# A change to a kernel

A Trainium2 kernel in raw Bass. Each change is traced through the code before it is run; then its result is given, and at the end why.

## The inputs

From the reference program:

~~~python
kernel_name = 'mk_adaln_attn_ffn_d1_seqx_r8_91f478'
~~~

The reference program's inputs, by name, type and shape:

~~~text
x: float32 [128, 32, 512]
cond_128: float32 [128, 128]
fside_S_0: float32 [32]
L0_cond_weight: float32 [32, 8, 9]
L0_cond_c_weight: float32 [32, 128]
L0_attn_q_codes: int32 [512, 4096]
L0_attn_q_scales: float32 [4, 4096]
L0_attn_k_codes: int32 [512, 1024]
L0_attn_k_scales: float32 [4, 1024]
L0_attn_v_codes: int32 [512, 1024]
L0_attn_v_scales: float32 [4, 1024]
L0_attn_o_codes: int32 [4096, 512]
L0_attn_o_scales: float32 [32, 512]
L0_cond2_W0: float32 [128, 128]
L0_cond2_b0: float32 [128]
L0_cond2_W1: float32 [128, 128]
L0_cond2_b1: float32 [128]
L0_cond2_W2: float32 [128, 8]
L0_cond2_b2: float32 [8]
L0_cond2_weight: float32 [8, 32, 32, 1]
L0_cond2_bias_k: float32 [8, 32]
L0_ffn_base_W: float32 [512, 512]
L0_ffn_gate_W: float32 [28, 512]
L0_ffn_lora_A: float32 [28, 8, 512]
L0_ffn_lora_B: float32 [28, 512, 8]
~~~

## The kernel

This version passes the check below. Parts that the changes do not touch are left out, as marked.

~~~python
from contextlib import ExitStack
import concourse.bass as bass
from concourse import mybir
F32 = mybir.dt.float32
F16 = mybir.dt.float16
BF16 = mybir.dt.bfloat16
I32 = mybir.dt.int32
U32 = mybir.dt.uint32
ALU = mybir.AluOpType
ACT = mybir.ActivationFunctionType
AX = mybir.AxisListType
P = 128
B, S, D = 128, 32, 512
TOKENS = B * S
TILES = TOKENS // P
TB = P // S
KT = D // P
CHUNK = 512
CHUNKS = TOKENS // CHUNK
# ... lines 20 to 26 stand in the diff
LT = LB + TAPS - 1
XTILES = 8
WKV, WQ, WO = 2 * KT * HD, KT * RF * HD, RF * D
WCODES = WKV + WQ + WO
PIECE = 1024
PIECES = WCODES // PIECE
FSCALE = 64.0
TINY = 1e-12
SM_SCALE = float(HD) ** -0.5
EXPERTS, RANK, LORA = 28, 8, 2.0
ER = EXPERTS * RANK
EH = ER // 2
GL = EXPERTS + ER
COND_K = 8
PASSES = ((0, 0), (0, 1), (1, 0))
class Rows:
    def __init__(self, nc):
        def dram(name, shape, dt=F16):
            return nc.dram_tensor(name, shape, dt, kind="Internal").ap()
        self.aggb = dram("aggb_rows", [B, S], F32)
        self.aggw = dram("aggw_rows", [B, 2, S * S])
# ... lines 48 to 54 stand in the diff
        banks = ctx.enter_context(nc.psum_tensor("banks", [P, 8, 512], F32))
        bank = [banks[:, n] for n in range(8)]
        accT = ctx.enter_context(nc.sbuf_tensor("accT", [P, NT, TOKENS], F32))
        hT = ctx.enter_context(nc.sbuf_tensor("hT", [P, CHUNKS, KT, 2, CHUNK], F16))
# ... lines 59 to 62 left out
class HeadWeights:
    def __init__(self, nc, c):
        def sb(name, shape, dt=F32):
            return c.enter_context(nc.sbuf_tensor(name, shape, dt))
        def sem(name):
            return c.enter_context(nc.semaphore(name))
        self.kv = sb("w_kv", [P, 2, WKV], F16)
# ... lines 70 to 76 stand in the diff
        self.rope_k = sb("rope_k", [P, 2, 2, S])
        self.cos2 = sb("cos2", [P, S])
        self.sin2 = sb("sin2", [P, S])
        self.mask_b = sb("mask_b", [P, CT * RF, S], BF16)
        self.ident = sb("ident", [P, P])
# ... lines 82 to 96 stand in the diff
        self.wait_piece(pool, g, 0)
        pool.tensor_scalar(self.kv[:, g % 2], self.codes[:, 0], -8.0, 1.0, ALU.add, ALU.mult).then_inc(self.piece_done, 1)
    def make_qo(self, pool, g, j):
        self.wait_piece(pool, g, j)
        dst = self.q[:, g % 2, (j - 1) * PIECE:j * PIECE] if j < 3 else self.o[:, g % 2, (j - 3) * PIECE:(j - 2) * PIECE]
        return pool.tensor_scalar(dst, self.codes[:, j % 2], -8.0, 1.0, ALU.add, ALU.mult).then_inc(self.piece_done, 1)
    def make_rope(self, pool, g):
        last_q = self.scales[:, g, 0:RF, KT - 1:KT].broadcast_to([P, RF, S])
        last_k = self.scales[:, g, K_ROW, KT - 1:KT].broadcast_to([P, S])
        for which, t in enumerate((self.cos2, self.sin2)):
            pool.tensor_tensor(self.rope_q[:, g % 2, which], t[:].unsqueeze(1).broadcast_to([P, RF, S]), last_q, ALU.mult)
            ins = pool.tensor_tensor(self.rope_k[:, g % 2, which], t[:], last_k, ALU.mult)
        return ins
def prepare_and_convolve(nc, c, a, bank, accT, hT, w, rows):
    def sb(name, shape, dt=F32):
        return c.enter_context(nc.sbuf_tensor(name, shape, dt))
    def sem(name):
        return c.enter_context(nc.semaphore(name))
    def sems(name, n):
        return [sem(f"{name}{m}") for m in range(n)]
    UNITS = KT * CGROUPS
    BLOCKS = P // LB
    HALF = P // 2
    xT = accT[:].rearrange("p n t -> p (n t)").rearrange("p (k g j b) -> p k g j b", k=KT, g=CGROUPS, j=BLOCKS)
    band = sb("band", [P, CGROUPS, CG, LT])
    h_f = sb("h_f", [P, 2, CG, P])
# ... lines 123 to 132 stand in the diff
    att = sb("att", [P, COND_K])
    att_T = sb("att_T", [COND_K, B])
    stat = sb("stat", [P, 4])
    agg_sb = sb("agg_sb", [P, S * S + S])
# ... lines 137 to 146 stand in the diff
    params_loaded = sem("params_loaded")
    kern_loaded = sem("kern_loaded")
    ident_loaded = sem("ident_loaded")
    band_loaded = sem("band_loaded")
    x_loaded = [sems(f"x_loaded{k}", CGROUPS) for k in range(KT)]
# ... lines 152 to 167 left out
    f_loaded = sems("f_loaded", 2)
    f_hi = sem("f_hi")
# ... lines 170 to 179 stand in the diff
    hT_hi = sem("hT_hi")
    hT_ready = sem("hT_ready")
# ... lines 182 to 195 left out
    def _(sp):
# ... lines 197 to 209 left out
        for dst, src in ((w.scales, a["scales"]), (w.cos2, a["cos2"]), (w.sin2, a["sin2"]), (mask_f, a["mask"])):
# ... lines 211 to 219 left out
        def store_f(m):
            _, dst, parts, cols = f_pieces[m]
# ... lines 222 to 233 left out
            load_f(j)
        for m in range(PIECES - 2, len(f_pieces)):
# ... lines 236 to 245 stand in the diff
    def _(pe):
        def conv(n):
# ... lines 248 to 258 left out
            for j in range(4):
                lo, hi = max(LB * j - PAD, 0), min(LB * j - PAD + LT, HALF)
                m0 = lo - (LB * j - PAD)
                pe.matmul(out[:, :, lo:hi], xT[:, k, g, j0 + j], band[:, g, :, m0:m0 + hi - lo], start=j == 0, stop=False,
                          skip_group_check=True)
# ... lines 264 to 273 left out
        def turn(t):
            u, half = t // 2, t % 2
            if t == 0:
                pe.wait_ge(ident_loaded, 16)
            pe.wait_ge(h_added, 2 * u + 2)
            if t >= 3:
                pe.wait_ge(hT_ready, t - 2)
            for s in range(4):
                mm = pe.transpose(bank[3 + t % 3][:, s * P:(s + 1) * P], h_f[:, u % 2, 4 * half + s], w.ident[:])
            mm.then_inc(hT_psum, 1)
# ... lines 284 to 301 left out
        for n in range(2 * UNITS):
# ... lines 303 to 308 left out
            if n in (4, 5):
# ... lines 310 to 312 left out
                m = n - 4
                pe.matmul(bank[7 - m], att_T[:], kern[:, 512 * m:512 * (m + 1)], start=True, stop=True).then_inc(agg_psum, 1)
# ... lines 315 to 323 stand in the diff
    def _(dve):
        def add_ctx(n):
# ... lines 326 to 350 left out
        def tables(m):
# ... lines 352 to 361 left out
            elif m == 4:
                dve.wait_ge(scale_step, 2)
                dve.tensor_tensor(w.scales[:], w.scales[:], w.ratios[:], ALU.add).then_inc(scale_step, 1)
            elif m < 5 + NKV // 2:
                dve.wait_ge(scale_step, 3)
                heads = slice(2 * (m - 5), 2 * (m - 4))
                dve.reciprocal(recips[:, heads], w.scales[:, heads]).then_inc(scale_step, 1)
# ... lines 369 to 390 stand in the diff
            dve.scalar_tensor_tensor(out=agg_hl[:, 1, cols], in0=agg_sb[:, cols], scalar=FSCALE, in1=agg_hl[:, 0, cols],
                                     op0=ALU.mult, op1=ALU.subtract).then_inc(agg_low, 1)
        def f_lows(m):
            _, _, parts, cols = f_pieces[m]
# ... lines 395 to 402 left out
        for n in range(2 * UNITS):
# ... lines 404 to 409 left out
            if n in (5, 6):
                m = n - 5
                dve.wait_ge(agg_psum, m + 1)
                dve.tensor_copy(agg_sb[:, 512 * m:512 * (m + 1)], bank[7 - m]).then_inc(agg_done, 1)
            if n == 7:
                dve.wait_ge(agg_psum, 3)
# ... lines 416 to 426 stand in the diff
                f_lows((n - 13) // 2)
        for t in range(2 * UNITS - 3, 2 * UNITS):
# ... lines 429 to 431 left out
        for n, (bias, src) in enumerate(((b0, bank[7]), (b1, bank[6]))):
# ... lines 433 to 456 left out
def attention_and_ffn(nc, c, a, banks, accT, hT, w, rows, out):
    def sb(name, shape, dt=F32):
        return c.enter_context(nc.sbuf_tensor(name, shape, dt))
    def sem(name):
        return c.enter_context(nc.semaphore(name))
    def sems(name, n):
        return [sem(f"{name}{m}") for m in range(n)]
    STEPS = NKV * CHUNKS
    FIRST = (0, 0, 0)
# ... lines 466 to 475 stand in the diff
    stats = sb("stats", [P, 3, CT * RF])
    o_hl = sb("o_hl", [P, 2, RF, CHUNK], F16)
    w_ready = sem("w_ready")
    mixw_zeroed = sem("mixw_zeroed")
    q_psum = sems("q_psum", RF)
# ... lines 481 to 483 left out
    v_psum = sem("v_psum")
    v_scaled = sem("v_scaled")
    scores_psum = sem("scores_psum")
    mask_written = sem("mask_written")
    pv_psum = sems("pv_psum", TB)
    o_psum = sems("o_psum", NT)
    o_scaled = sems("o_scaled", NT)
    k_moved = sem("k_moved")
    k_cos_done = sem("k_cos_done")
    k_sin_done = sem("k_sin_done")
# ... lines 494 to 504 stand in the diff
    exp_done = sem("exp_done")
    sum_done = sem("sum_done")
    inv_done = sem("inv_done")
    probs = sem("probs")
# ... lines 509 to 519 left out
    aggb = hT[:, 4:6].rearrange("p c k a t -> p (c k a t)").bitcast(F32)
    x_f = hT[:, 6:8].rearrange("p c k a t -> p (c k a t)").bitcast(F32).rearrange("p (t d) -> p t d", d=D)
    x_hl = w.q[:, 0].rearrange("p (n h d) -> p n h d", n=2, h=2)
# ... lines 523 to 536 stand in the diff
    mixw_loaded = sem("mixw_loaded")
    aggb_loaded = sem("aggb_loaded")
    iota_loaded = sem("iota_loaded")
    x_loaded = sems("xt_loaded", XTILES)
# ... lines 541 to 562 left out
    s_bank, kv_bank = banks[:, 6], banks[:, 7]
# ... lines 564 to 576 left out
    def at(step):
        return step[0] * CHUNKS + step[1]
# ... lines 579 to 585 left out
    def table(t, parts=slice(0, P)):
# ... lines 587 to 589 left out
    def _(sp):
        def wait_chunk(ch):
# ... lines 592 to 594 left out
            sp.wait_ge(v_psum, KT * (STEPS - CHUNKS + ch + 1))
        x_rows = a["x"].rearrange("(t p) l -> t p l", p=P)
        out_rows = out.rearrange("(t p) l -> t p l", p=P)
        def load_x(t):
            sp.dma_start(tile_of(t), x_rows[t]).then_inc(x_loaded[t % XTILES], 16)
# ... lines 600 to 620 stand in the diff
            g, ch, _ = i
            if g < NKV - 1:
                return
            if ch == 1:
                sp.dma_start(iota[:], a["iota"].partition_broadcast(P)).then_inc(iota_loaded, 16)
# ... lines 626 to 634 left out
            elif ch == 6:
                load_mixw(1)
                wait_chunk(5)
                sp.dma_start(aggb, rows.aggb.rearrange("b s -> (b s)").partition_broadcast(P)).then_inc(aggb_loaded, 16)
        def load_mixw(h):
# ... lines 640 to 662 stand in the diff
        for t in range(TILES - 1):
            store(t)
# ... lines 665 to 672 left out
    def _(pe):
        def project_q(n, tile, kt):
            if kt:
                pe.wait_ge(q_scaled[tile], 3 * at(n) + kt)
# ... lines 677 to 685 stand in the diff
                mm = pe.matmul(banks[:, tile], w.q[:, n[2], kt * RF * HD + tile * HD:kt * RF * HD + (tile + 1) * HD],
                               hT[:, n[1], kt, hp], start=kt == 0 and hp == 0, stop=hp == 1, skip_group_check=True)
            mm.then_inc(q_psum[tile], 1)
        def project_k(n, kt):
            if kt:
                pe.wait_ge(k_scaled, 3 * at(n) + kt)
            else:
                if n[1] == 0 and n[0]:
                    pe.wait_ge(w_ready, n[0])
                if at(n):
                    pe.wait_ge(v_moved, at(n))
            for hp in range(2):
                mm = pe.matmul(kv_bank, w.kv[:, n[2], kt * HD:(kt + 1) * HD], hT[:, n[1], kt, hp],
                               start=kt == 0 and hp == 0, stop=hp == 1, skip_group_check=True)
            mm.then_inc(k_psum, 1)
        def project_v(n, kt):
            if kt:
# ... lines 703 to 717 stand in the diff
            if at(i) == 0:
                pe.matmul(s_bank, w.ident_b[:], w.mask_b[:].rearrange("p n s -> p (n s)"), start=True, stop=False,
                          skip_group_check=True)
            for j in range(CT):
                for b in range(TB):
                    t = j * P + b * S
                    mm = pe.matmul(s_bank[b * S:(b + 1) * S, j * P:(j + 1) * P], k_f[:, 0, t:t + S], q_f[:, :, t:t + S],
                                   start=False, stop=j == CT - 1, skip_group_check=True)
            mm.then_inc(scores_psum, 1)
        def values(p, blocks):
            if blocks[0] == 0:
                if at(p):
# ... lines 730 to 739 stand in the diff
            for j in range(CT):
                for m, (vp, pp) in enumerate(PASSES):
                    for b in blocks:
                        block_rows = slice(b * S, (b + 1) * S)
                        mm = pe.matmul(pv_bank(p, b)[:, j * P:(j + 1) * P], v_hl[block_rows, p[1] % 2, vp, j],
                                       pT_hl[block_rows, pp, j * P:(j + 1) * P], start=j == 0 and m == 0, stop=m == 2, skip_group_check=True)
                        if j == CT - 1 and m == 2:
                            mm.then_inc(pv_psum[b], 1)
        def output(p, tile, h):
            if h:
# ... lines 750 to 756 stand in the diff
            for op in range(2):
                mm = pe.matmul(o_bank(tile), w.o[:, p[2], h * D + tile * P:h * D + (tile + 1) * P], o_hl[:, op, h],
                               start=h == 0 and op == 0, stop=op == 1, skip_group_check=True)
            mm.then_inc(o_psum[tile], 1)
        def transpose_acc(t):
# ... lines 762 to 768 left out
            for k in range(KT):
                mm = pe.transpose(xT_bank[:, k * P:(k + 1) * P], accT[:, k, t * P:(t + 1) * P], w.ident[:])
# ... lines 771 to 829 left out
        def lora_transpose(t):
# ... lines 831 to 835 left out
            for h in range(2):
                mm = pe.transpose(loraT_bank[:, h * P:(h + 1) * P], lora[:, t % 2, h * EH:(h + 1) * EH], w.ident[:])
            mm.then_inc(loraT_psum, 1)
        def lora_out(t):
# ... lines 840 to 842 left out
            for h in range(2):
                for i, (lp, wp) in enumerate(PASSES):
                    mm = pe.matmul(base_bank(t), loraT[:, t % 2, lp, h], lb[:, wp, h], start=False,
                                   stop=h == 1 and i == 2, skip_group_check=True)
            mm.then_inc(ffn_psum, 1)
# ... lines 848 to 923 stand in the diff
        project_k(FIRST, 0)
        project_q(FIRST, 1, 0)
        project_q(FIRST, 0, 1)
# ... lines 927 to 935 left out
        project_q(FIRST, 3, 2)
        project_q(FIRST, 1, 3)
        project_k(FIRST, 3)
# ... lines 939 to 953 stand in the diff
        scores(LAST)
        output(PRIOR, 0, 2)
# ... lines 956 to 1025 left out
    @block.vector
    def _(dve):
# ... lines 1028 to 1039 stand in the diff
        def turn_cos(n, pair):
# ... lines 1041 to 1064 stand in the diff
        def write_mask(i):
            if at(i):
# ... lines 1067 to 1078 left out
        def softmax_T(i):
            dve.wait_ge(probs, at(i) + 1)
            if at(i):
                dve.wait_ge(p_ready, at(i))
            dve.transpose(pT[:], sc[:]).then_inc(probs_T, 1)
        def out_low(p, b):
            dve.wait_ge(out_hi[b], at(p) + 1)
            hi, lo = (o_hl[:, part].rearrange("p h (j b q) -> p b j h q", b=TB, q=S)[:, b] for part in range(2))
            dve.tensor_tensor(lo, pv_bank(p, b).rearrange("p (j h q) -> p j h q", h=RF, q=S), hi, ALU.subtract).then_inc(out_ready[b], 1)
# ... lines 1088 to 1148 left out
        def finish(t):
# ... lines 1150 to 1152 left out
            dve.scalar_tensor_tensor(out=res[:, t % 2], in0=base_bank(t), scalar=1 / FSCALE, in1=tile_of(t),
                                     op0=ALU.mult, op1=ALU.add).then_inc(res_done, 1)
        def body(n, i, p, r):
# ... lines 1156 to 1214 stand in the diff
        scores_T(LAST)
        softmax_max(LAST)
# ... lines 1217 to 1265 left out
        for c in range(2):
# ... lines 1267 to 1269 left out
            dve.scalar_tensor_tensor(out=res[:, t % 2, half(c)], in0=end_bank(c), scalar=1 / FSCALE, in1=tile_of(t)[:, half(c)],
                                     op0=ALU.mult, op1=ALU.add).then_inc(res_done, 1)
    @block.gpsimd
    def _(pool):
        def rotate_k_sin(n):
# ... lines 1275 to 1282 stand in the diff
            ins.then_inc(k_sin_done, 1)
        def rotate_k_cos(n):
            pool.wait_ge(k_sin_done, at(n) + 1)
            pool.tensor_tensor(by_s(k_f[:, 0]), by_s(k_f[:, 0]), table(w.rope_k[:, n[2], 0]), ALU.mult).then_inc(k_cos_done, 1)
        def add_k(n):
# ... lines 1288 to 1299 stand in the diff
                               ALU.subtract).then_inc(shifted, 1)
        def normalize(i):
            pool.wait_ge(inv_done, at(i) + 1)
            pool.tensor_tensor(by_s(sc[:]), by_s(sc[:]), stats[:, 2].unsqueeze(2).broadcast_to([P, CT * RF, S]),
# ... lines 1304 to 1322 stand in the diff
        def dequantize(i):
            g, ch, _ = i
            if g == NKV - 1:
                if ch in (3, 4):
                    for tile in range(RF):
                        pool.wait_ge(q_psum[tile], KT * at(i))
                    pool.wait_ge(k_psum, KT * at(i))
                    pool.wait_ge(v_psum, KT * at(i))
                    pool.memset(part[ch - 1].bitcast(F32), 0.0).then_inc(mixw_zeroed, 1)
                return
            if ch == 0:
                if g:
                    pool.wait_ge(v_psum, KT * CHUNKS * g)
                w.make_kv(pool, g + 1)
            elif 2 <= ch < 6:
                if ch == 2 and g:
                    for tile in range(RF):
                        pool.wait_ge(q_psum[tile], KT * CHUNKS * g)
                if ch == 4 and g:
                    for tile in range(NT):
                        pool.wait_ge(o_psum[tile], RF * CHUNKS * g)
                w.make_qo(pool, g + 1, ch - 1)
            elif ch == 6:
                w.make_rope(pool, g + 1).then_inc(w_ready, 1)
        def x_low(t):
            pool.wait_ge(xs_hi, t + 1)
            pool.tensor_tensor(x_hl[:, t % 2, 1], tile_of(t), x_hl[:, t % 2, 0], ALU.subtract).then_inc(xs_ready, 1)
        def y_low(t):
            pool.wait_ge(y_hi, t + 1)
            pool.tensor_tensor(y_hl[:, t % 2, 1], y_f[:, t % 2], y_hl[:, t % 2, 0], ALU.subtract).then_inc(y_ready, 1)
# ... lines 1353 to 1383 stand in the diff
        p_high(LAST)
# ... lines 1385 to 1392 left out
    def _(act):
# ... lines 1394 to 1399 stand in the diff
                act.wait_ge(scores_psum, at(n))
            act.activation(k_f[:, 0], kv_bank, ACT.Copy).then_inc(k_moved, 1)
        def scale_o(p, tile, h):
            act.wait_ge(o_psum[tile], RF * at(p) + h + 1)
            act.activation(o_bank(tile), o_bank(tile), ACT.Copy, scale=w.ratios[:, p[0], RF + tile, h:h + 1]).then_inc(o_scaled[tile], 1)
        def out_high(p, b):
            act.wait_ge(pv_psum[b], at(p) + 1)
            hi = o_hl[:, 0].rearrange("p h (j b q) -> p b j h q", b=TB, q=S)[:, b]
            act.activation(hi, pv_bank(p, b).rearrange("p (j h q) -> p j h q", h=RF, q=S), ACT.Copy).then_inc(out_hi[b], 1)
# ... lines 1409 to 1414 stand in the diff
        def y_high(t):
            act.wait_ge(y_added, t + 1)
            act.activation(y_hl[:, t % 2, 0], y_f[:, t % 2], ACT.Copy).then_inc(y_hi, 1)
# ... lines 1418 to 1420 left out
        def lora_high(t):
            act.wait_ge(loraT_psum, t + 1)
            act.activation(loraT[:, t % 2, 0], loraT_bank.rearrange("p (h t) -> p h t", h=2), ACT.Copy).then_inc(loraT_hi, 1)
# ... lines 1424 to 1466 stand in the diff
                scale_q(n, 2, 2)
            if p:
                scale_o(p, 2, 2)
# ... lines 1470 to 1475 stand in the diff
        scale_q(FIRST, 0, 1)
        scale_q(FIRST, 2, 0)
        scale_q(FIRST, 1, 1)
        scale_q(FIRST, 0, 2)
        scale_q(FIRST, 3, 1)
        scale_q(FIRST, 1, 2)
        scale_q(FIRST, 2, 1)
        scale_q(FIRST, 3, 2)
# ... lines 1484 to 1496 stand in the diff
        scale_o(PRIOR, 1, 2)
        x_high(1)
        exp(LAST)
# ... lines 1500 to 1545 left out
def kernel(**inputs):
# ... lines 1547 to 1550 left out
    def cols(codes, perm=None):
        n = codes.shape[1] // NKV
        return codes.reshape(KT, P, NKV, n).transpose(2, 1, 0, 3).reshape(NKV, P, KT * n)
    def split_dims(m, heads):
        return m.reshape(m.shape[0], heads, HD // 2, 2).transpose(0, 1, 3, 2).reshape(m.shape[0], -1)
    codes = np.concatenate([
        cols(split_dims(i["L0_attn_k_codes"], NKV)), cols(i["L0_attn_v_codes"]),
        cols(split_dims(i["L0_attn_q_codes"], 32)),
        i["L0_attn_o_codes"].reshape(NKV, RF, P, D).transpose(0, 2, 1, 3).reshape(NKV, P, RF * D)], axis=2)
# ... lines 1560 to 1566 stand in the diff
    band = np.zeros((CG, LB, CGROUPS, CG, LT), np.float32)
    taps = i["L0_cond_weight"].reshape(CGROUPS, CG, CG, TAPS).transpose(2, 0, 1, 3)
    for at in range(LB):
        band[:, at, :, :, at:at + TAPS] = taps[..., ::-1]
    t, s = np.arange(S)[:, None], np.arange(S)[None, :]
    arrays = {
        "x": i["x"].reshape(TOKENS, D),
        "xT": i["x"].reshape(B, CGROUPS, CG, KT, P // LB, LB).transpose(2, 5, 3, 1, 4, 0).reshape(P, KT, CGROUPS, P // LB, B),
        "band": band.reshape(P, CGROUPS, CG, LT),
        "params": np.concatenate([
# ... lines 1577 to 1584 stand in the diff
        "scales": scales,
        "base_T": i["L0_ffn_base_W"].T.reshape(KT, P, D).transpose(1, 0, 2),
# ... lines 1587 to 1593 left out
        "mask": np.tile(np.where(t > s, np.float32(-1e30), np.float32(0)), (TB, 1)),
# ... lines 1595 to 1603 left out
~~~

## The check

Each version is built for the chip and then run in the instruction-level simulator with its race detector on. The run must end, and the outputs must be finite and agree with the reference within bounds. A version can fail by a data race, a semaphore race, a deadlock, NaN or inf, wrong values, a read of memory that it has not written, or a refusal by the build. The simulator fills memory that was never written with NaN and refuses most reads of bytes that still belong to an earlier tile.

## Change 1, to the kernel above

~~~diff
--- before.py
+++ after.py
@@ -20,7 +20,7 @@
 CT = CHUNK // P
 NKV, RF, HD = 8, 4, 128
 NT = D // P
-ROWS, K_ROW = RF + NT + 1, RF + NT
+ROWS, K_ROW, V_ROW = RF + NT + 2, RF + NT, RF + NT + 1
 TAPS, PAD, CGROUPS = 9, 4, 4
 CG = S // CGROUPS
 LB = P // CG
@@ -48,7 +48,6 @@
         self.base = dram("base_rows", [P, 2, KT, D])
         self.gl = dram("gl_rows", [P, 2, KT, GL])
         self.lb = dram("lb_rows", [EH, 2, 2, D])
-        self.vt = dram("vt_rows", [NKV, KT * HD], F32)
 def layer(nc, a, out):
     rows = Rows(nc)
     with ExitStack() as ctx:
@@ -70,7 +69,6 @@
         self.q = sb("w_q", [P, 2, WQ], F16)
         self.o = sb("w_o", [P, 2, WO], F16)
         self.codes = sb("codes", [P, 2, PIECE], I32)
-        self.v_table = sb("v_table", [P, 2, KT, HD])
         self.scales = sb("scales", [P, NKV, ROWS, KT])
         self.ratios = sb("ratios", [P, NKV, ROWS, KT])
         self.rope_q = sb("rope_q", [P, 2, 2, RF, S])
@@ -82,15 +80,12 @@
         self.ident_b = sb("ident_b", [P, P], BF16)
         self.codes_loaded = [sem(f"codes_loaded{n}") for n in range(2)]
         self.piece_done = sem("piece_done")
-        self.v_table_loaded = sem("v_table_loaded")
     def load_piece(self, sp, a, g, j):
         if j >= 2:
             sp.wait_ge(self.piece_done, PIECES * g + j - 1)
         elif g:
             sp.wait_ge(self.piece_done, PIECES * g - j)
         sp.dma_start(self.codes[:, j % 2], a["codes"][g, :, j * PIECE:(j + 1) * PIECE]).then_inc(self.codes_loaded[j % 2], 16)
-    def load_v_table(self, sp, rows, g):
-        sp.dma_start(self.v_table[:, g % 2].rearrange("p k d -> p (k d)"), rows.vt[g].partition_broadcast(P)).then_inc(self.v_table_loaded, 16)
     def wait_piece(self, pool, g, j):
         pool.wait_ge(self.codes_loaded[j % 2], 16 * ((PIECES + 1 - j % 2) // 2 * g + j // 2 + 1))
     def make_kv(self, pool, g):
@@ -123,10 +118,10 @@
     params = sb("params", [P, a["params"].shape[1]])
     at = 0
     parts = []
-    for cols in (B, P, 1, S, S, P, 1, COND_K, COND_K, NKV * KT):
+    for cols in (B, P, 1, S, S, P, 1, COND_K, COND_K):
         parts.append(params[:, at:at + cols])
         at += cols
-    cond_T, w0, b0, cw_T, fside, w1, b1, w2, b2, v_scales = parts
+    cond_T, w0, b0, cw_T, fside, w1, b1, w2, b2 = parts
     kern = sb("kern", [COND_K, S * S + S])
     ctx_sb = sb("ctx_sb", [P, S])
     hid = sb("hid", [P, 2, B])
@@ -137,10 +132,6 @@
     mask_f = sb("mask_f", [P, S])
     recips = sb("recips", [P, NKV, ROWS, KT])
     agg_hl = sb("agg_hl", [P, 2, S * S], F16)
-    v_inv = sb("v_inv", [P, NKV, KT])
-    v_ratios = sb("v_ratios", [P, NKV, KT])
-    v_mask = sb("v_mask", [P, NKV, KT])
-    v_rows = sb("v_rows", [NKV * KT, HD])
     f_src = sb("f_src", [P, 2, 512])
     f_hl = sb("f_hl", [P, 2, 2, 512], F16)
     zeroed = sem("zeroed")
@@ -170,10 +161,6 @@
     f_low = sem("f_low")
     f_stored = sems("f_stored", 2)
     scale_step = sem("scale_step")
-    v_step = sem("v_step")
-    v_rows_psum = sem("v_rows_psum")
-    v_rows_done = sem("v_rows_done")
-    v_rows_stored = sem("v_rows_stored")
     conv_psum = sem("conv_psum")
     h_added = sem("h_added")
     hT_psum = sem("hT_psum")
@@ -236,10 +223,7 @@
             store_f(m)
             if m + 2 < len(f_pieces):
                 load_f(m + 2)
-        sp.wait_ge(v_rows_done, 1)
-        sp.dma_start(rows.vt.rearrange("g (k d) -> (g k) d", d=HD), v_rows[:]).then_inc(v_rows_stored, 16)
         sp.wait_ge(agg_stored, 32)
-        sp.wait_ge(v_rows_stored, 16)
         for m in range(2):
             sp.wait_ge(f_stored[m], 16 * len(f_pieces) // 2)
     @block.tensor
@@ -315,9 +299,6 @@
             if n == 6:
                 pe.wait_ge(agg_done, 1)
                 pe.matmul(bank[7][:, 0:S], att_T[:], kern[:, S * S:], start=True, stop=True).then_inc(agg_psum, 1)
-            if n == 18:
-                pe.wait_ge(v_step, 6)
-                pe.transpose(bank[6][0:NKV * KT, 0:HD], v_ratios[:].rearrange("p g k -> p (g k)"), w.ident[:]).then_inc(v_rows_psum, 1)
         turn(2 * UNITS - 2)
         turn(2 * UNITS - 1)
     @block.vector
@@ -369,22 +350,6 @@
             else:
                 dve.wait_ge(scale_step, 3 + NKV // 2)
                 dve.tensor_tensor(w.ratios[:, :, :, 0:KT - 1], w.scales[:, :, :, 0:KT - 1], recips[:, :, :, 1:KT], ALU.mult)
-        def v_table(m):
-            vs = v_scales.rearrange("p (g k) -> p g k", k=KT)
-            if m:
-                dve.wait_ge(v_step, m)
-            if m == 0:
-                dve.tensor_tensor(v_inv[:], vs, vs, ALU.mult).then_inc(v_step, 1)
-            elif m == 1:
-                dve.tensor_scalar(v_mask[:], v_inv[:], TINY * TINY, 2 * TINY, ALU.is_lt, ALU.mult).then_inc(v_step, 1)
-            elif m == 2:
-                dve.tensor_tensor(vs, vs, v_mask[:], ALU.add).then_inc(v_step, 1)
-            elif m == 3:
-                dve.reciprocal(v_inv[:], vs).then_inc(v_step, 1)
-            elif m == 4:
-                dve.tensor_tensor(v_ratios[:, :, 0:KT - 1], vs[:, :, 0:KT - 1], v_inv[:, :, 1:KT], ALU.mult).then_inc(v_step, 1)
-            else:
-                dve.tensor_copy(v_ratios[:, :, KT - 1], vs[:, :, KT - 1]).then_inc(v_step, 1)
         def agg_lows(m):
             dve.wait_ge(agg_hi, 1)
             cols = slice(512 * m, 512 * (m + 1))
@@ -416,11 +381,6 @@
                 dve.tensor_copy(agg_sb[:, S * S:], bank[7][:, 0:S]).then_inc(agg_done, 1)
             if n in (10, 11):
                 agg_lows(n - 10)
-            if 8 <= n < 14:
-                v_table(n - 8)
-            if n == 19:
-                dve.wait_ge(v_rows_psum, 1)
-                dve.tensor_copy(v_rows[:], bank[6][0:NKV * KT, 0:HD]).then_inc(v_rows_done, 1)
             if n >= 12 and n % 2 == 0:
                 tables(n // 2 - 6)
             if 13 <= n < 13 + 2 * len(f_pieces) and n % 2:
@@ -466,10 +426,10 @@
     BEFORE, PRIOR, LAST = ((NKV - 1, ch, (NKV - 1) % 2) for ch in range(CHUNKS - 3, CHUNKS))
     q_f = sb("q_f", [P, RF, CHUNK])
     q_sin = sb("q_sin", [P, 2, CHUNK])
-    q_sw = sb("q_sw", [P, 2, CHUNK])
     k_f = sb("k_f", [P, 2, CHUNK])
     v_hl = sb("v_hl", [P, 2, 2, CT, HD], F16)
-    v_f = sb("v_f", [P, CT, HD])
+    v_f = sb("v_f", [P, CHUNK])
+    vT_hl = sb("vT_hl", [P, 2, CHUNK], F16)
     sc = sb("sc", [P, CHUNK])
     pT = sb("pT", [P, CHUNK])
     pT_hl = sb("pT_hl", [P, 2, CHUNK], F16)
@@ -494,11 +454,11 @@
     k_ready = sem("k_ready")
     q_cos_done = sems("q_cos_done", 2)
     q_sin_done = sems("q_sin_done", 2)
-    q_swapped = sems("q_swapped", 2)
     q_ready = sems("q_ready", 2)
     v_hi = sem("v_hi")
     v_moved = sem("v_moved")
     v_ready = sem("v_ready")
+    v_turned = sem("v_turned")
     sc_read = sem("sc_read")
     max_done = sem("max_done")
     shifted = sem("shifted")
@@ -523,14 +483,14 @@
     y_hl = w.o[:, 0].rearrange("p (n h d) -> p n h d", n=2, h=2)
     y_f = w.codes[:, 0].bitcast(F32).rearrange("p (n d) -> p n d", n=2)
     res = w.codes[:, 1].bitcast(F32).rearrange("p (n d) -> p n d", n=2)
-    lora = q_sw[:, 0, 0:2 * ER].rearrange("p (n e) -> p n e", n=2)
+    lora = q_sin[:, 0, 0:2 * ER].rearrange("p (n e) -> p n e", n=2)
     loraT = w.kv[0:EH, 0].rearrange("p (n l h t) -> p n l h t", n=2, l=2, h=2)
     iota = sb("iota", [P, EXPERTS])
     logits = sb("logits", [P, 2, EXPERTS])
     top = sb("top", [P, 2, 8])
     top_at = sb("top_at", [P, 2, 8], U32)
     topv = sb("topv", [P, 2, 8])
-    gates = q_sw[:, 1, 0:4 * EXPERTS].rearrange("p (n m e) -> p n m e", n=2, m=2)
+    gates = sb("gates", [P, 2, 2, EXPERTS])
     base_loaded = sem("base_loaded")
     gl_loaded = sem("gl_loaded")
     lb_loaded = sem("lb_loaded")
@@ -600,21 +560,16 @@
         def store(t):
             sp.wait_ge(res_done, t + 1)
             sp.dma_start(out_rows[t], res[:, t % 2]).then_inc(out_stored[t % 2], 16)
-        def swap(n, pair):
-            sp.wait_ge(q_sin_done[pair], at(n) + 1)
-            if pair or at(n):
-                sp.wait_ge(q_ready[1 - pair], at(n) + pair)
-            for h in range(2):
-                sp.dma_start(q_sw[64 * h:64 * (h + 1)], q_sin[64 * (1 - h):64 * (2 - h)]).then_inc(q_swapped[pair], 16)
+        def turn_v(n):
+            sp.wait_ge(v_ready, at(n) + 1)
+            if at(n) >= 2:
+                sp.wait_ge(pv_psum[TB - 1], at(n) - 1)
+            sp.dma_start(v_hl[:, n[1] % 2].rearrange("p v j d -> p (v j) d"), vT_hl[:].rearrange("p v t -> p (v t)"),
+                         transpose=True).then_inc(v_turned, 16)
         def load_weights(i):
             g, ch, _ = i
-            if g + 1 < NKV:
-                if ch in (1, 3, 4):
-                    w.load_piece(sp, a, g + 1, {1: 2, 3: 3, 4: 4}[ch])
-                if ch == 2:
-                    if g:
-                        sp.wait_ge(v_moved, CHUNKS * g)
-                    w.load_v_table(sp, rows, g + 1)
+            if g + 1 < NKV and ch in (1, 3, 4):
+                w.load_piece(sp, a, g + 1, {1: 2, 3: 3, 4: 4}[ch])
             if g + 2 < NKV and ch in (5, 6):
                 w.load_piece(sp, a, g + 2, 6 - ch)
         def load_ffn(i):
@@ -640,23 +595,19 @@
             for b in range(TB):
                 sp.dma_start(mixw[b * S:(b + 1) * S, h, :, b * S:(b + 1) * S],
                              rows.aggw[:, h].rearrange("(t b) (i o) -> b i t o", b=TB, i=S)[b]).then_inc(mixw_loaded, 16)
-        w.load_v_table(sp, rows, 0)
         for j in range(2):
             w.load_piece(sp, a, 1, j)
         def body(n, i, p, r):
             if i:
-                swap(i, 1)
+                turn_v(i)
             if i:
                 load_weights(i)
                 load_ffn(i)
-            if n:
-                swap(n, 0)
-        swap(FIRST, 0)
         program(body)
-        swap(LAST, 1)
         wait_chunk(6)
         for t in range(XTILES // 2):
             load_x(t)
+        turn_v(LAST)
         wait_chunk(7)
         for t in range(XTILES // 2, XTILES):
             load_x(t)
@@ -677,9 +628,9 @@
             else:
                 if n[1] == 0 and n[0]:
                     pe.wait_ge(w_ready, n[0])
-                if at(n) and tile in (0, 2):
+                if at(n) and tile in (0, 3):
+                    pe.wait_ge(q_sin_done[tile // 2], at(n))
                     pe.wait_ge(q_cos_done[tile // 2], at(n))
-                    pe.wait_ge(q_sin_done[tile // 2], at(n))
                 if tile == 1 and at(n) >= 2:
                     pe.wait_ge(out_ready[3], at(n) - 1)
             for hp in range(2):
@@ -703,15 +654,13 @@
                 pe.wait_ge(v_scaled, 3 * at(n) + kt)
             else:
                 pe.wait_ge(k_moved, at(n) + 1)
-            for j in range(CT):
-                for hp in range(2):
-                    mm = pe.matmul(kv_bank[:, j * HD:(j + 1) * HD], hT[:, n[1], kt, hp, j * P:(j + 1) * P],
-                                   w.kv[:, n[2], (KT + kt) * HD:(KT + kt + 1) * HD], start=kt == 0 and j == 0 and hp == 0,
-                                   stop=hp == 1, skip_group_check=True)
+            for hp in range(2):
+                mm = pe.matmul(kv_bank, w.kv[:, n[2], (KT + kt) * HD:(KT + kt + 1) * HD], hT[:, n[1], kt, hp],
+                               start=kt == 0 and hp == 0, stop=hp == 1, skip_group_check=True)
             mm.then_inc(v_psum, 1)
         def scores(i):
+            pe.wait_ge(k_ready, at(i) + 1)
             pe.wait_ge(q_ready[1], at(i) + 1)
-            pe.wait_ge(k_ready, at(i) + 1)
             pe.wait_ge(q_ready[0], at(i) + 1)
             if at(i):
                 pe.wait_ge(mask_written, at(i))
@@ -730,10 +679,10 @@
                     pe.wait_ge(acc_added[3], at(p))
                     pe.wait_ge(acc_added[2], at(p))
                 pe.wait_ge(p_ready, at(p) + 1)
-                pe.wait_ge(v_ready, at(p) + 1)
+                pe.wait_ge(v_turned, 16 * (at(p) + 1))
                 if p != LAST:
+                    pe.wait_ge(q_sin_done[0], at(p) + 2)
                     pe.wait_ge(q_cos_done[0], at(p) + 2)
-                    pe.wait_ge(q_sin_done[0], at(p) + 2)
             else:
                 for b in range(2):
                     pe.wait_ge(out_ready[b], at(p) + 1)
@@ -750,7 +699,7 @@
                 pe.wait_ge(o_scaled[tile], 3 * at(p) + h)
             else:
                 if tile == 0:
-                    for b in (1, 2, 0, 3):
+                    for b in (0, 1, 2, 3):
                         pe.wait_ge(out_ready[b], at(p) + 1)
                 if tile >= 2:
                     pe.wait_ge(acc_added[tile - 2], at(p) + 1)
@@ -848,76 +797,72 @@
         def body(n, i, p, r):
             if n:
                 project_q(n, 0, 0)
+            if i:
+                project_v(i, 0)
             if p:
                 values(p, range(TB))
             if n:
                 project_q(n, 0, 1)
             if i:
+                project_v(i, 1)
+            if n:
+                project_q(n, 3, 0)
+                project_q(n, 0, 2)
+            if i:
                 project_v(i, 2)
             if n:
+                project_q(n, 1, 0)
                 project_q(n, 2, 0)
-                project_q(n, 3, 0)
-                project_q(n, 1, 0)
-                project_q(n, 0, 2)
             if i:
                 project_v(i, 3)
-            if n:
-                project_q(n, 2, 1)
-                project_q(n, 1, 1)
             if p:
                 output(p, 0, 0)
                 output(p, 1, 0)
             if n:
+                project_q(n, 1, 1)
                 project_k(n, 0)
             if p:
                 output(p, 0, 1)
+                output(p, 1, 1)
+            if i:
+                scores(i)
+            if p:
+                output(p, 0, 2)
+                output(p, 1, 2)
+            if n:
+                project_k(n, 1)
+                project_q(n, 1, 2)
+            if p:
+                output(p, 0, 3)
+                output(p, 1, 3)
             if n:
                 project_q(n, 3, 1)
-            if p:
-                output(p, 1, 1)
-            if n:
-                project_k(n, 1)
-            if p:
-                output(p, 0, 2)
-            if i:
-                scores(i)
-            if p:
-                output(p, 1, 2)
-                output(p, 0, 3)
-            if n:
+                project_q(n, 1, 3)
+            if p:
+                output(p, 2, 0)
+                output(p, 3, 0)
+            if n:
+                project_q(n, 0, 3)
                 project_k(n, 2)
-                project_q(n, 1, 2)
-            if p:
-                output(p, 1, 3)
-            if n:
-                project_q(n, 0, 3)
-            if p:
-                output(p, 2, 0)
+                project_q(n, 2, 1)
+            if p:
+                output(p, 2, 1)
+                output(p, 3, 1)
+            if n:
+                project_q(n, 3, 2)
+                project_q(n, 2, 2)
+            if p:
+                output(p, 2, 2)
             if n:
                 project_k(n, 3)
-                project_q(n, 1, 3)
-            if p:
-                output(p, 3, 0)
-                output(p, 2, 1)
-            if n:
-                project_v(n, 0)
-            if p:
-                output(p, 3, 1)
-            if n:
-                project_q(n, 2, 2)
-            if p:
-                output(p, 2, 2)
-            if n:
-                project_v(n, 1)
             if p:
                 output(p, 3, 2)
             if n:
-                project_q(n, 3, 2)
+                project_q(n, 2, 3)
             if p:
                 output(p, 2, 3)
                 output(p, 3, 3)
             if n:
-                project_q(n, 2, 3)
                 project_q(n, 3, 3)
         project_q(FIRST, 0, 0)
         project_q(FIRST, 3, 0)
@@ -939,15 +884,15 @@
         project_q(FIRST, 2, 2)
         project_q(FIRST, 3, 3)
         project_q(FIRST, 2, 3)
-        project_v(FIRST, 0)
-        project_v(FIRST, 1)
         program(body)
+        project_v(LAST, 0)
         values(PRIOR, range(TB))
-        project_v(LAST, 2)
+        project_v(LAST, 1)
         output(PRIOR, 0, 0)
         output(PRIOR, 1, 0)
+        project_v(LAST, 2)
+        output(PRIOR, 0, 1)
         project_v(LAST, 3)
-        output(PRIOR, 0, 1)
         transpose_acc(0)
         output(PRIOR, 1, 1)
         transpose_acc(1)
@@ -1028,12 +973,16 @@
         def scale_k(n, kt):
             dve.wait_ge(k_psum, KT * at(n) + kt + 1)
             dve.tensor_scalar(kv_bank, kv_bank, w.ratios[:, n[0], K_ROW, kt:kt + 1], None, ALU.mult).then_inc(k_scaled, 1)
-        def turn(n, pair, which, dst):
-            t = w.rope_q[:, n[2], which, 2 * pair:2 * pair + 2].unsqueeze(2).broadcast_to([P, 2, CHUNK // S, S])
-            q = banks[:, 2 * pair:2 * pair + 2].rearrange("p t (b s) -> p t b s", s=S)
+        def scale_v(n, kt):
+            dve.wait_ge(v_psum, KT * at(n) + kt + 1)
+            dve.tensor_scalar(kv_bank, kv_bank, w.ratios[:, n[0], V_ROW, kt:kt + 1], None, ALU.mult).then_inc(v_scaled, 1)
+        def turn(n, pair, which, src, dst):
+            n_parts = src.stop - src.start
+            t = w.rope_q[src, n[2], which, 2 * pair:2 * pair + 2].unsqueeze(2).broadcast_to([n_parts, 2, CHUNK // S, S])
+            q = banks[src, 2 * pair:2 * pair + 2].rearrange("p t (b s) -> p t b s", s=S)
             return dve.tensor_tensor(dst.rearrange("p t (b s) -> p t b s", s=S), q, t, ALU.mult)
         def wait_q(n, pair):
-            for tile in ((1, 0), (3, 2))[pair]:
+            for tile in ((0, 1), (3, 2))[pair]:
                 dve.wait_ge(q_psum[tile], KT * at(n) + KT)
             if n[1] == 0 and n[0]:
                 dve.wait_ge(w_ready, n[0])
@@ -1041,24 +990,14 @@
             wait_q(n, pair)
             if at(n):
                 dve.wait_ge(scores_psum, at(n))
-            turn(n, pair, 0, q_f[:, 2 * pair:2 * pair + 2]).then_inc(q_cos_done[pair], 1)
+            turn(n, pair, 0, slice(0, P), q_f[:, 2 * pair:2 * pair + 2]).then_inc(q_cos_done[pair], 1)
         def turn_sin(n, pair):
+            if pair or at(n):
+                dve.wait_ge(q_ready[1 - pair], at(n) + pair)
             wait_q(n, pair)
-            if pair or at(n):
-                dve.wait_ge(q_swapped[1 - pair], 32 * (at(n) + pair))
-            turn(n, pair, 1, q_sin[:]).then_inc(q_sin_done[pair], 1)
-        def scale_v(n, kt):
-            dve.wait_ge(v_psum, KT * at(n) + kt + 1)
-            if n[1] == 0 and kt == 0:
-                dve.wait_ge(w.v_table_loaded, 16 * (n[0] + 1))
-            v = kv_bank.rearrange("p (j d) -> p j d", d=HD)
-            table = w.v_table[:, n[2], kt].unsqueeze(1).broadcast_to([P, CT, HD])
-            if kt < KT - 1:
-                dve.tensor_tensor(v, v, table, ALU.mult).then_inc(v_scaled, 1)
-            else:
-                if at(n):
-                    dve.wait_ge(v_ready, at(n))
-                dve.tensor_tensor(v_f[:], v, table, ALU.mult).then_inc(v_moved, 1)
+            for h in range(2):
+                ins = turn(n, pair, 1, slice(64 * (1 - h), 64 * (2 - h)), q_sin[64 * h:64 * (h + 1)])
+            ins.then_inc(q_sin_done[pair], 1)
         def scores_T(i):
             dve.wait_ge(scores_psum, at(i) + 1)
             dve.transpose(sc[:], s_bank).then_inc(sc_read, 1)
@@ -1156,59 +1095,50 @@
             if i:
                 turn_cos(i, 1)
                 turn_sin(i, 1)
+                scale_v(i, 1)
             if p:
                 out_low(p, 3)
-            if i:
-                scale_v(i, 2)
-            if p:
-                out_low(p, 0)
                 out_low(p, 2)
                 out_low(p, 1)
-            if i:
-                scale_v(i, KT - 1)
+                out_low(p, 0)
+            if n:
+                scale_k(n, 0)
+            if i:
                 write_mask(i)
             if n:
-                scale_k(n, 0)
                 scale_k(n, 1)
             if i:
                 scores_T(i)
                 softmax_max(i)
             if p:
                 add_out(p, 0)
-            if n:
-                scale_k(n, 2)
-            if p:
                 add_out(p, 1)
             if i:
                 softmax_sum(i)
                 softmax_inverse(i)
             if n:
+                scale_k(n, 2)
+                turn_cos(n, 0)
+            if i:
+                softmax_T(i)
+            if n:
                 turn_sin(n, 0)
-                scale_v(n, 0)
-                turn_cos(n, 0)
-            if i:
-                softmax_T(i)
-            if n:
-                scale_v(n, 1)
             if p:
                 add_out(p, 2)
                 add_out(p, 3)
         scale_k(FIRST, 0)
         scale_k(FIRST, 1)
         scale_k(FIRST, 2)
+        turn_cos(FIRST, 0)
         turn_sin(FIRST, 0)
-        scale_v(FIRST, 0)
-        turn_cos(FIRST, 0)
-        scale_v(FIRST, 1)
         program(body)
         turn_cos(LAST, 1)
         turn_sin(LAST, 1)
+        scale_v(LAST, 1)
         out_low(PRIOR, 3)
-        scale_v(LAST, 2)
-        out_low(PRIOR, 0)
         out_low(PRIOR, 2)
         out_low(PRIOR, 1)
-        scale_v(LAST, KT - 1)
+        out_low(PRIOR, 0)
         write_mask(LAST)
         add_x(0)
         add_x(1)
@@ -1275,8 +1205,7 @@
             pool.wait_ge(k_moved, at(n) + 1)
             if at(n):
                 pool.wait_ge(k_ready, at(n))
-            if at(n) >= 1:
-                pool.wait_ge(probs, at(n) + 0)
+            pool.wait_ge(q_ready[0], at(n) + 1)
             for h in range(2):
                 src = slice(64 * (1 - h), 64 * (2 - h))
                 ins = pool.tensor_tensor(by_s(k_f[64 * h:64 * (h + 1), 1]), by_s(k_f[src, 0]), table(w.rope_k[:, n[2], 1], src), ALU.mult)
@@ -1288,12 +1217,9 @@
             pool.wait_ge(k_cos_done, at(n) + 1)
             pool.tensor_tensor(k_f[:, 0], k_f[:, 0], k_f[:, 1], ALU.add).then_inc(k_ready, 1)
         def add_q(n, pair):
-            pool.wait_ge(q_swapped[pair], 32 * (at(n) + 1))
-            pool.wait_ge(q_cos_done[pair], at(n) + 1)
-            if at(n) == 0 and pair == 0:
-                pool.wait_ge(k_sin_done, 1)
+            pool.wait_ge(q_sin_done[pair], at(n) + 1)
             q = q_f[:, 2 * pair:2 * pair + 2]
-            pool.tensor_tensor(q, q, q_sw[:], ALU.add).then_inc(q_ready[pair], 1)
+            pool.tensor_tensor(q, q, q_sin[:], ALU.add).then_inc(q_ready[pair], 1)
         def shift(i):
             pool.wait_ge(max_done, at(i) + 1)
             pool.tensor_tensor(by_s(sc[:]), by_s(sc[:]), stats[:, 0].unsqueeze(2).broadcast_to([P, CT * RF, S]),
@@ -1304,19 +1230,17 @@
                                ALU.mult).then_inc(probs, 1)
         def p_high(i):
             pool.wait_ge(probs_T, at(i) + 1)
-            if i != LAST:
-                pool.wait_ge(k_sin_done, at(i) + 2)
             if at(i):
                 pool.wait_ge(pv_psum[TB - 1], at(i))
             pool.tensor_copy(pT_hl[:, 0], pT[:]).then_inc(p_hi, 1)
         def v_high(n):
             pool.wait_ge(v_moved, at(n) + 1)
-            if at(n) >= 2:
-                pool.wait_ge(pv_psum[TB - 1], at(n) - 1)
-            pool.tensor_copy(v_hl[:, n[1] % 2, 0], v_f[:]).then_inc(v_hi, 1)
+            if at(n):
+                pool.wait_ge(v_turned, 16 * at(n))
+            pool.tensor_copy(vT_hl[:, 0], v_f[:]).then_inc(v_hi, 1)
         def v_low(n):
             pool.wait_ge(v_hi, at(n) + 1)
-            pool.tensor_tensor(v_hl[:, n[1] % 2, 1], v_f[:], v_hl[:, n[1] % 2, 0], ALU.subtract).then_inc(v_ready, 1)
+            pool.tensor_tensor(vT_hl[:, 1], v_f[:], vT_hl[:, 0], ALU.subtract).then_inc(v_ready, 1)
         def p_low(i):
             pool.wait_ge(p_hi, at(i) + 1)
             pool.tensor_tensor(pT_hl[:, 1], pT[:], pT_hl[:, 0], ALU.subtract).then_inc(p_ready, 1)
@@ -1353,31 +1277,27 @@
         def body(n, i, p, r):
             if i:
                 rotate_k_cos(i)
+                add_q(i, 1)
                 add_k(i)
-                add_q(i, 1)
+                dequantize(i)
+                shift(i)
                 v_high(i)
                 v_low(i)
-                dequantize(i)
-                shift(i)
                 normalize(i)
-            if n:
-                rotate_k_sin(n)
-            if i:
                 p_high(i)
                 p_low(i)
             if n:
                 add_q(n, 0)
+                rotate_k_sin(n)
+        add_q(FIRST, 0)
         rotate_k_sin(FIRST)
-        add_q(FIRST, 0)
         program(body)
         rotate_k_cos(LAST)
+        add_q(LAST, 1)
         add_k(LAST)
-        add_q(LAST, 1)
         x_low(0)
         x_low(1)
         shift(LAST)
-        v_high(LAST)
-        v_low(LAST)
         y_low(0)
         normalize(LAST)
         x_low(2)
@@ -1394,6 +1314,9 @@
         def scale_q(n, tile, kt):
             act.wait_ge(q_psum[tile], KT * at(n) + kt + 1)
             act.activation(banks[:, tile], banks[:, tile], ACT.Copy, scale=w.ratios[:, n[0], tile, kt:kt + 1]).then_inc(q_scaled[tile], 1)
+        def scale_v(n, kt):
+            act.wait_ge(v_psum, KT * at(n) + kt + 1)
+            act.activation(kv_bank, kv_bank, ACT.Copy, scale=w.ratios[:, n[0], V_ROW, kt:kt + 1]).then_inc(v_scaled, 1)
         def move_k(n):
             act.wait_ge(k_psum, KT * at(n) + KT)
             if at(n):
@@ -1409,6 +1332,11 @@
         def exp(i):
             act.wait_ge(shifted, at(i) + 1)
             act.activation(sc[:], sc[:], ACT.Exp, scale=SM_SCALE).then_inc(exp_done, 1)
+        def move_v(n):
+            act.wait_ge(v_psum, KT * at(n) + KT)
+            if at(n):
+                act.wait_ge(v_ready, at(n))
+            act.activation(v_f[:], kv_bank, ACT.Copy, scale=w.scales[:, n[0], V_ROW, KT - 1:KT]).then_inc(v_moved, 1)
         def x_high(t):
             act.wait_ge(x_ready, t + 1)
             act.activation(x_hl[:, t % 2, 0], tile_of(t), ACT.Copy).then_inc(xs_hi, 1)
@@ -1424,43 +1352,48 @@
         def body(n, i, p, r):
             if n:
                 scale_q(n, 0, 0)
-            if p:
+            if i:
+                scale_v(i, 0)
+            if p:
+                out_high(p, 1)
+                out_high(p, 2)
                 out_high(p, 3)
-                out_high(p, 2)
                 out_high(p, 0)
             if n:
                 scale_q(n, 0, 1)
-            if p:
-                out_high(p, 1)
-            if n:
-                scale_q(n, 2, 0)
+                scale_q(n, 3, 0)
+                scale_q(n, 0, 2)
+            if i:
+                scale_v(i, 2)
+            if n:
                 scale_q(n, 1, 0)
-                scale_q(n, 3, 0)
-                scale_q(n, 2, 1)
+            if i:
+                move_v(i)
             if p:
                 scale_o(p, 0, 0)
                 scale_o(p, 1, 0)
+            if n:
+                scale_q(n, 1, 1)
+            if p:
                 scale_o(p, 0, 1)
                 scale_o(p, 1, 1)
             if n:
-                scale_q(n, 0, 2)
+                scale_q(n, 2, 0)
             if p:
                 scale_o(p, 0, 2)
-            if n:
-                scale_q(n, 1, 1)
-            if p:
                 scale_o(p, 1, 2)
             if n:
+                scale_q(n, 1, 2)
+            if i:
+                exp(i)
+            if n:
                 scale_q(n, 3, 1)
-                scale_q(n, 1, 2)
-            if i:
-                exp(i)
             if p:
                 scale_o(p, 2, 0)
-            if n:
-                move_k(n)
-            if p:
                 scale_o(p, 3, 0)
+            if n:
+                scale_q(n, 2, 1)
+            if p:
                 scale_o(p, 2, 1)
                 scale_o(p, 3, 1)
             if n:
@@ -1470,6 +1403,7 @@
                 scale_o(p, 3, 2)
             if n:
                 scale_q(n, 3, 2)
+                move_k(n)
         scale_q(FIRST, 0, 0)
         scale_q(FIRST, 3, 0)
         scale_q(FIRST, 1, 0)
@@ -1484,13 +1418,16 @@
         move_k(FIRST)
         scale_q(FIRST, 2, 2)
         program(body)
+        scale_v(LAST, 0)
+        out_high(PRIOR, 1)
+        out_high(PRIOR, 2)
         out_high(PRIOR, 3)
-        out_high(PRIOR, 2)
         out_high(PRIOR, 0)
-        out_high(PRIOR, 1)
         scale_o(PRIOR, 0, 0)
         scale_o(PRIOR, 1, 0)
+        scale_v(LAST, 2)
         scale_o(PRIOR, 0, 1)
+        move_v(LAST)
         scale_o(PRIOR, 1, 1)
         x_high(0)
         scale_o(PRIOR, 0, 2)
@@ -1560,7 +1497,8 @@
     scales = np.concatenate([
         split_dims(i["L0_attn_q_scales"], 32).reshape(KT, NKV, RF, P).transpose(3, 1, 2, 0),
         i["L0_attn_o_scales"].reshape(NKV, RF, NT, P).transpose(3, 0, 2, 1),
-        split_dims(i["L0_attn_k_scales"], NKV).reshape(KT, NKV, 1, P).transpose(3, 1, 2, 0)], axis=2)
+        split_dims(i["L0_attn_k_scales"], NKV).reshape(KT, NKV, 1, P).transpose(3, 1, 2, 0),
+        i["L0_attn_v_scales"].reshape(KT, NKV, 1, P).transpose(3, 1, 2, 0)], axis=2)
     inv_freq = (1.0 / np.float32(10000.0) ** (np.arange(0, HD, 2, dtype=np.float32) / np.float32(HD))).astype(np.float32)
     f = np.arange(S, dtype=np.float32)[None, :] * inv_freq[:, None]
     cos, sin = np.cos(f), np.sin(f)
@@ -1577,8 +1515,7 @@
             i["cond_128"].T, i["L0_cond2_W0"], i["L0_cond2_b0"].reshape(P, 1), i["L0_cond_c_weight"].T,
             np.broadcast_to(i["fside_S_0"].reshape(1, S), (P, S)), i["L0_cond2_W1"],
             i["L0_cond2_b1"].reshape(P, 1), i["L0_cond2_W2"],
-            np.broadcast_to(i["L0_cond2_b2"].reshape(1, COND_K), (P, COND_K)),
-            i["L0_attn_v_scales"].reshape(KT, NKV, HD).transpose(2, 1, 0).reshape(HD, NKV * KT)], axis=1),
+            np.broadcast_to(i["L0_cond2_b2"].reshape(1, COND_K), (P, COND_K))], axis=1),
         "kern": np.concatenate([i["L0_cond2_weight"].reshape(COND_K, S, S).transpose(0, 2, 1).reshape(COND_K, S * S),
                                 i["L0_cond2_bias_k"].reshape(COND_K, S)], axis=1),
         "codes": codes,
~~~

### Trace

1. Hunks in order.
 - Constants: ROWS 9 to 10, with V_ROW = 9. `rows.vt`, `v_table`, `v_table_loaded` and `load_v_table` go.
 - Prepare phase: the v_scales column of params, the `v_inv`, `v_ratios`, `v_mask` and `v_rows` buffers, their semaphores, DMA and PE transpose go.
 - Attention buffers: `q_sw` and `q_swapped` go. `v_f` becomes [P, CHUNK]; `vT_hl` and `v_turned` arrive; `lora` moves into q_sin and `gates` gets its own buffer.
 - SP: `swap` becomes `turn_v`, a transposing DMA from vT_hl to v_hl.
 - PE: V is computed transposed into kv_bank (bank 7); the body is reordered, and V(i) moves wholly into body i.
 - DVE: `turn` writes halves with a partition shift; scale_v covers only kt 1 there; the body is reordered.
 - Pool: rotate_k_sin, add_q, v_high, v_low and p_high change; the body and the epilogue are reordered.
 - ACT: scale_v (kt 0, 2) and move_v are added; reordered.
 - Host: scales gain V rows, and params lose a block.

2. Space. Gone: q_sw 4096 B and v_table 4096 B per partition, plus the v_* buffers. Added: vT_hl 2048 B, gates 448 B, and 128 B for each of the scales, ratios and recips tables. The total shrinks.

3. Params. The host drops the last block of NKV*KT columns, and the split tuple drops the same last entry. The two agree.

4. V weights. `w.scales[:, n[0], V_ROW, KT - 1:KT]` needs row 9. The host concatenates q (4), o (4), k (1), v (1), which gives 10 rows. The ratio update takes all rows, so V_ROW ratios are written where the K ratios are.

5. Operands of the new turn_sin. One input is PSUM `banks[src]`, the other SBUF `w.rope_q[src]`, both at the same start partition; the output starts 64 partitions away. There is only one PSUM input and one SBUF input, so neither the single-PSUM-input limit nor the two-SBUF-input hang in the Trainium skill's VectorE page applies.

6. q_sin reuse. Could turn_sin(n, 0) overwrite q_sin before add_q(i, 1) reads it? `dve.wait_ge(q_ready[1 - pair], at(n) + pair)` needs q_ready[1] >= at(n), which is add_q(i, 1). For pair 1 it needs q_ready[0] >= at(i)+1. Both closed.

7. v_scaled is now raised by ACT (kt 0, 2) and DVE (kt 1). Step 0: V(0,0) gives v_psum 1, ACT raises v_scaled to 1, V(0,1) gives v_psum 2, DVE raises it to 2, V(0,2) gives 3, ACT raises it to 3, then V(0,3). Each increment is caused by the preceding one, so the thresholds have one meaning.

8. kv_bank ownership. V(i,0) waits k_moved at(i)+1; K(n,0) waits v_moved at(n), raised by move_v(i), which itself waits for v_psum 4*at(i)+4. Closed.

9. The transposing DMA. It is issued from SP, the dtype is F16, the destination is SBUF and there are 128 partitions; these meet the conditions on engine, dtype, destination and partition dim on the Trainium skill's DMA page. It reads [P, 1024] and writes [P, 8, 128]. All transposes come from one queue, so the two-stream corruption does not arise. vT_hl reuse: v_high waits `v_turned, 16 * at(n)`. v_hl slot reuse: turn_v waits pv_psum[3] >= at(n)-1.

10. Queue order for a middle trip, n=s+1, i=s, p=s-1. PE reaches V(i,1) after values(p), whose p_ready and v_turned come from the previous body. DVE does turn_cos(i,1) and turn_sin(i,1) before PE's Q(n,3,0) needs them. ACT passes scale_v(i,2), scale_q(n,1,0), move_v(i), each after its PE matmul. K(n,0) precedes scores(i); DVE does scale_k(n,0), write_mask(i), then scale_k(n,1) after K(n,1), then scores_T(i). No cycle shows in the steady body.

11. SP in the body: turn_v(i) now precedes load_weights(i). Could Pool's dequantize(i), which precedes v_high(i), need a piece that SP loads only after turn_v(i)? At ch 3, make_qo takes piece 2, loaded in body ch 1; at ch 4 piece 3, loaded in body ch 3; at ch 5 piece 4, loaded in body ch 4. Each load comes from an earlier body, so no cycle.

12. Last trip and epilogue. The Pool epilogue calls rotate_k_cos(LAST), add_k(LAST), shift(LAST) and normalize(LAST) outside the body, so the body never runs with i = LAST; its last i is PRIOR (step 62). With NKV = 8 and CHUNKS = 1024*... = TOKENS/CHUNK = 4096/512 = 8, at(LAST) = 63.

13. Who makes V for LAST? ACT still has `move_v(LAST)`, giving v_moved 64. The Pool epilogue hunk has `-        v_high(LAST)` and `-        v_low(LAST)` and no plus line restores them: after `shift(LAST)` comes `y_low(0)`, then `normalize(LAST)`. The hunk header counts 31 old and 27 new lines, which matches the lines printed, so nothing is hidden in it. The Pool lines after p_high(LAST) are left out but unchanged; they would hold another v_high(LAST) only if the passing version ran it twice.

14. Counts. v_low increments v_ready once per body i, for steps 0 to 62, so it ends at 63. SP runs `turn_v(LAST)`, which waits `sp.wait_ge(v_ready, at(n) + 1)`, that is 64. No printed increment remains to supply the 64th. Does another engine raise v_ready? Only v_low does in the new code.

15. Consequence. SP stays at turn_v(LAST), so load_x(4..7) and all stores behind it are never issued. v_turned stops at 16*63 = 1008, while PE's values(LAST) waits for `16 * (at(p) + 1)` = 1024. PE, and every engine behind it, waits for ever.

16. Remaining places. add_q dropped its q_cos_done wait and relies on turn_cos preceding turn_sin on the DVE queue, which the Trainium skill calls strict FIFO; a race report there is possible but less likely than the stall. `lora` in q_sin is first written after add_q(LAST, 1), the last reader of q_sin, and fits 448 of 512 elements.

17. Weighing. The missing v_high(LAST)/v_low(LAST) pair starves a wait on every schedule, whatever the timing. The steady body looks sound in order and buffers, so the expected first failure is a hang at turn_v(LAST), seen as a deadlock by the simulator.

Verdict before the run: it deadlocks (chance of passing: 4 in 100).

### Result

The version deadlocked.

~~~text
DeadlockException: Deadlock detected!
simulate(): machine quiescent with 76 timeline(s) still parked — deadlock:
  core 0 I-1231: parked on SemWait { wait: SyncWait { sync_type: semaphore, id: 192, ant_name: Some("v_ready"), wait_mode: sem_ge_imm, wait_value: Some(64), wait_reg: None }, receive_overhead_ns: 0 }
  core 0 I-13973: parked on SemWait { wait: SyncWait { sync_type: semaphore, id: 193, ant_name: Some("v_turned"), wait_mode: sem_ge_imm, wait_value: Some(1024), wait_reg: None }, receive_overhead_ns: 29 }
~~~

## Trying a fix

Steps 13 to 15 found it: the `v_ready` wait for 64 is `turn_v(LAST)`, and the `v_turned` wait for 1024 is `values(LAST)`. The patch restores the dropped `v_high(LAST)` and `v_low(LAST)` pair, placed before `x_low(0)` because its inputs need nothing later on Pool.

~~~diff
--- before.py
+++ after.py
@@ -1296,4 +1296,6 @@
         add_q(LAST, 1)
         add_k(LAST)
+        v_high(LAST)
+        v_low(LAST)
         x_low(0)
         x_low(1)
~~~

`v_low(LAST)` supplies `v_ready` 64, so SP transposes and `v_turned` reaches 1024. `v_high(LAST)` needs `v_moved` 64, which ACT raises before `x_high(0)`, and `v_turned` 1008, which was issued in the body, so no cycle appears. No buffer or semaphore is added. What remains is the tail that never ran, chiefly the later tiles of `lora` in `q_sin` and of the new `gates` buffer; its left-out lines could hide a race. A pass is likely. Chance of passing: 84 in 100.

The patched version passed the check.

The run confirms that the restored pair ends the deadlock and that the tail behind it, with `lora` in `q_sin` and the new `gates`, passes the check; the patched version was not run on a chip. The patch cures the fault and gives up no part of the change. `x_low(0)` now queues behind the pair; the pair's old place after `shift(LAST)` is another place to mend, untested here.

## Why change 1 failed

The rule comes from the code and the message: a wait for a count that no remaining instruction can supply never ends. Before the change, the same `v_high(LAST)` and `v_low(LAST)` pair in Pool's epilogue, after `shift(LAST)`, supplied the last count. ACT's added `move_v(LAST)` does not replace it: it fills `v_f` but does not split it into `vT_hl`.

A chip would hang too, because the missing increment is absent from the program whatever the timing. Not run on a chip.

The trace in hindsight. Steps 13 to 15 decided it, and they hold.

Step 12 takes the last body trip from the epilogue calls, since `program` is left out. Step 13 rests partly on the unprinted Pool lines after `p_high(LAST)`. The deadlock and the two-line repair settle both.

The doubt in step 16, a race from the dropped `q_cos_done` wait, is not met in the patched version, which keeps `add_q` in that form. That pass speaks for the simulator only. The same holds for the transposing DMA of step 9, which the patched version also keeps.

To carry over. When a change reorders a software-pipelined kernel with a hand-written epilogue, count for each semaphore the increments over all steps, LAST included, against the largest value waited for. Check that every stage of a reworked chain (here `move_v`, `v_high`, `v_low`, `turn_v`) still has its LAST call.
